# A change to a kernel

A Trainium2 kernel in raw Bass. Each change is traced through the code before it is run; then its result is given, and at the end why.

## The inputs

From the reference program:

~~~python
kernel_name = 'mk_vit_tower_d1_tok_img768_r4_92568a'
~~~

The reference program's inputs, by name, type and shape:

~~~text
x: float32 [16, 3, 64, 64]
L0_tok_W0: float32 [64, 48]
L0_tok_b0: float32 [64]
L0_tok_W1: float32 [64, 192]
L0_tok_b1: float32 [64]
L0_tok_W2: float32 [64, 768]
L0_tok_b2: float32 [64]
L0_tok_Wf: float32 [192, 192]
L0_tok_bf: float32 [192]
L0_tok_idx0: int32 [4096]
L0_tok_idx1: int32 [1024]
L0_tok_idx2: int32 [256]
L0_attn_w_inp: float32 [1, 192, 576]
L0_attn_b_inp: float32 [576]
L0_attn_w_out: float32 [1, 192, 192]
L0_attn_b_out: float32 [192]
L0_attn_omega: float32 [16, 16]
L0_ffn_v_w: float32 [192]
L0_ffn_v_b: float32 []
L0_ffn_gate_w: float32 [192, 8]
L0_ffn_gate_b: float32 [8]
L0_ffn_w1: float32 [8, 192, 768]
L0_ffn_b1: float32 [8, 768]
L0_ffn_w2: float32 [8, 768, 192]
L0_ffn_b2: float32 [8, 192]
L0_ffn_out_w: float32 [2, 192]
L0_ffn_out_b: float32 [192]
L0_ffn_bk_scale: float32 [192]
~~~

## The kernel

This version passes the check below. Parts that the changes do not touch are left out, as marked.

~~~python
from contextlib import ExitStack
import numpy as np
import concourse.bass as bass
from concourse import mybir
F32, F32R, BF16 = mybir.dt.float32, mybir.dt.float32r, mybir.dt.bfloat16
U32, I32 = mybir.dt.uint32, mybir.dt.int32
ALU = mybir.AluOpType
ACT = mybir.ActivationFunctionType
AX = mybir.AxisListType.X
P = 128
B, T, D = 16, 256, 192
NT = B * T // P
TJ = T // P
KH = D // 2
EMB = 64
H, DH, NF = 12, 16, 16
HW = NF + 1
# ... lines 18 to 20 left out
HC = H // 2
NE, FF = 8, 768
GP = 5 * (NE + 1)
TW = 2 * P
REGION = B * T + TW
NSLOT = NE * REGION + TW
XW = D + EMB
NTILE = (2 * B * T + NE * (TW - 1)) // TW
# ... lines 29 to 43 left out
def wait_apart(eng, sem, value):
    eng.wait_ge(sem, value)
    eng.nop(nofuse=True)
def tokens_block(nc, a, keep, c, h_dram, x2_dram, tbl_dram):
    with ExitStack() as ctx:
        sb = lambda n, s, d=F32: ctx.enter_context(nc.sbuf_tensor("t_" + n, s, d))
        sem = lambda n: ctx.enter_context(nc.semaphore(n))
        ident_r, ew1 = keep["ident_r"], keep
        ident, made = ident_r[:].bitcast(F32), sb("made", [P, P])
        lent = keep["w2s"][:].rearrange("p n u d -> p (n u d)").bitcast(F32)
        at = [0]
# ... lines 55 to 63 left out
        t1 = borrow(96, B, 2, 64)
# ... lines 65 to 70 left out
        w1 = sb("w1", [96, 2, EMB])
        w2 = sb("w2", [48, 16, EMB])
        bias = sb("bias", [P, 3])
        up2 = sb("up2", [P, TJ, 16])
        top = sb("top", [P, B, EMB])
        wf02 = sb("wf02", [P, D])
# ... lines 77 to 86 stand in the diff
        raw = hs.rearrange("p b j d -> p (b j d)").rearrange("p (n r f) -> p n r f", n=2, r=RING)
        raw_a, raw_b = raw[:, 0], raw[:, 1]
        bank = [ctx.enter_context(nc.psum_tensor(f"tk{i}", [P, 512], F32)) for i in range(8)]
        idx_in, params_in, up1_in, top_in = sem("idx_in"), sem("params_in"), sem("up1_in"), sem("top_in")
        got1, got2, got0 = sem("got1"), sem("got2"), [sem(f"got0_{t}") for t in range(TJ)]
        const_ready, zeros_ready = sem("ident_ready"), sem("zeros_ready")
# ... lines 93 to 105 stand in the diff
        def wait_out(eng, *which):
            for par in range(2):
                n = [number[g] for g in which if number[g] % 2 == par]
                if n:
                    eng.wait_ge(group_out[par], max(n) // 2 + 1)
        @block.sync
        def _(sp):
            sp.dma_start(idx[:], a["idx"].bitcast(U32)).then_inc(idx_in, 16)
            for dst, src in ((w2[:], a["w2"]), (w1[:], a["w1"]), (bias[:], a["tok_b"]), (up2[:], a["up2"]),
                             (wf02[0:EMB], a["wf"][0:EMB]), (wf02[EMB:P], a["wf"][2 * EMB:]),
                             (wf1[0:EMB], a["wf"][EMB:2 * EMB]), (wf1[EMB:EMB + 1], a["bf"])):
                sp.dma_start(dst, src).then_inc(params_in, 16)
            sp.dma_start(top[0:EMB], a["w0_b0"].unsqueeze(1).broadcast_to([EMB, B, EMB])).then_inc(top_in, 16)
            sp.dma_start(fine[EMB:P], a["up1"].unsqueeze(1).broadcast_to([EMB, B, T])).then_inc(up1_in, 16)
            sp.wait_ge(pads_ready, 3)
            sp.dma_start(tbl_dram.rearrange("(p n) c -> p (n c)", p=P), pads[:].rearrange("p n c -> p (n c)")).then_inc(pads_out, 16)
            sp.dma_start(x2_dram[B * T:].rearrange("(j p) c -> p j c", j=2), no_row[:].unsqueeze(1).broadcast_to([P, 2, XW])).then_inc(pads_out, 16)
            of_expert = lambda rows, e: a["ew1"][rows, 2 * e:2 * e + 2].rearrange("k u f -> k (u f)")
            for e in range(NE):
                if e == RING:
                    sp.wait_ge(omega_zero, 1)
# ... lines 127 to 133 stand in the diff
                    sp.wait_ge(w1_low, 2 * (e - RING + 1))
                sp.dma_start(raw_a[:, e % RING], of_expert(slice(0, P), e)).then_inc(raw_in[e % RING], 16)
                for r in (0, EMB):
                    sp.dma_start(raw_b[r:r + EMB, e % RING], of_expert(slice(P, D), e)).then_inc(raw_in[e % RING], 16)
            h_half = h_dram.rearrange("p b (j d) -> p b j d", j=TJ)
            for t in range(TJ):
                for q in range(B // 4):
# ... lines 141 to 143 left out
                    if t and q == 1:
                        sp.wait_ge(h_out[0], 16 * (B // 4))
                        sp.wait_ge(h_out[1], 16)
                        sp.dma_start(c["hb"][:, 0], h_half[:, 0]).then_inc(c["h_in"], 16)
            sp.wait_ge(pads_out, 32)
        @block.gpsimd
        def _(pool):
            nc.gpsimd.memset(made[:], 0.0).then_inc(const_ready, 1)
            pool.wait_ge(const_ready, 1)
            nc.gpsimd.affine_select(out=made[:], in_=made[:], compare_op=ALU.not_equal, fill=1.0, base=0,
                                    pattern=[[-1, P]], channel_multiplier=1).then_inc(const_ready, 1)
            pool.wait_ge(const_ready, 2)
            nc.gpsimd.tensor_copy(ident_r[:], made[:]).then_inc(const_ready, 1)
            nc.gpsimd.iota(pad_id[:], [[1, NSLOT // P]], base=0, channel_multiplier=NSLOT // P).then_inc(pad_id_ready, 1)
# ... lines 158 to 166 left out
            nc.gpsimd.memset(top[EMB:P], 0.0).then_inc(zeros_ready, 1)
            pool.wait_ge(zeros_ready, 1)
            nc.gpsimd.memset(o1[EMB:EMB + 1], 1.0).then_inc(zeros_ready, 1)
# ... lines 170 to 180 left out
            g.iota(c["eight"][:], [[1, NE]], base=0, channel_multiplier=0,
                   allow_small_or_imprecise_dtypes=True).then_inc(const_made, 1)
            g.iota(c["region"][:], [[REGION, NE]], base=0, channel_multiplier=0,
                   allow_small_or_imprecise_dtypes=True).then_inc(const_made, 1)
# ... lines 185 to 188 left out
            g.affine_select(out=causal[:], in_=causal[:], compare_op=ALU.is_ge, fill=0.0, base=0,
                            pattern=[[1, P]], channel_multiplier=-1).then_inc(const_shaped, 1)
            g.affine_select(out=before[:], in_=before[:], compare_op=ALU.is_gt, fill=0.0, base=0,
                            pattern=[[1, P]], channel_multiplier=-1).then_inc(const_shaped, 1)
            g.affine_select(out=block_mask[:], in_=block_mask[:], compare_op=ALU.is_ge, fill=0.0, base=0,
                            pattern=[[-NF, HC], [0, VW]], channel_multiplier=1).then_inc(const_shaped, 1)
            g.affine_select(out=own_head[:, 0:1], in_=own_head[:, 0:1], compare_op=ALU.is_gt, fill=0.0, base=half,
                            pattern=[[0, 1]], channel_multiplier=-1).then_inc(const_shaped, 1)
            g.affine_select(out=own_head[:, 1:2], in_=own_head[:, 1:2], compare_op=ALU.is_ge, fill=0.0, base=-half,
                            pattern=[[0, 1]], channel_multiplier=1).then_inc(const_shaped, 1)
            pool.wait_ge(const_shaped, 5)
            g.affine_select(out=block_mask[:], in_=block_mask[:], compare_op=ALU.is_gt, fill=0.0, base=NF,
                            pattern=[[NF, HC], [0, VW]], channel_multiplier=-1).then_inc(const_cut, 1)
            pool.wait_ge(const_cut, 1)
        @block.tensor
        def _(pe):
            pe.wait_ge(const_ready, 3)
            for n, (what, k) in enumerate(groups):
                ps = bank[n % 8]
# ... lines 208 to 220 left out
                elif what == "p2":
# ... lines 222 to 224 left out
                    for j in range(16):
                        last = pe.matmul(ps[EMB:P, 0:B * 16], w2[:, j], v[:, j % 2, j // 2], start=j == 0, stop=j == 15)
                elif what == "p1":
                    wait_out(pe, ("t1", 2), ("t1", 3))
# ... lines 229 to 239 stand in the diff
                        wait_out(pe, ("p2", 0), ("p1", 0), ("p1", 1))
                        pe.wait_ge(top_in, 16)
                        pe.wait_ge(zeros_ready, 2)
                    for m in range(2):
                        b, cut = 2 * k + m, slice(m * D, (m + 1) * D)
                        pe.matmul(ps[0:EMB, cut], top[:, b], wf02[:], start=True, stop=True)
                        last = pe.matmul(ps[EMB:P, cut], o1[:, b * 64:(b + 1) * 64], wf1[:], start=True, stop=True)
# ... lines 247 to 253 left out
                else:
                    t, n2 = k // 8, k % 8
                    if k == 0:
                        pe.wait_ge(up1_in, 16)
                    wait_out(pe, ("t0", 4 * t + n2 // 2), ("mix", n2))
                    for m in range(2):
# ... lines 260 to 267 stand in the diff
                ps = bank[n % 8]
                for e in weights_before.get((what, k), ()):
                    weights(e)
                if what == "t1" and k == par and par == 0:
                    eng.wait_ge(got1, 16 * 8)
                    copy(r1[:], g1[:].rearrange("p j b q -> p b j q")).then_inc(regrouped1, 1)
                if what == "t0" and k % 4 == (par - number[("t0", k - k % 4)]) % 2:
                    t, half = k // 4, slice(8 * par, 8 * par + 8)
                    if t == 0:
                        eng.wait_ge(params_in, 16 * 8)
                        copy(r0[:, par, :, 48:], up2[:, par].unsqueeze(1).broadcast_to([P, B, 16])).then_inc(up2_spread, 1)
                    eng.wait_ge(got0[t], 16 * 16)
                    copy(r0[:, t, half, 0:48].rearrange("p b (j e) -> p b j e", e=3),
                         g0[:, t].rearrange("p j (b e) -> p b j e", e=3)[:, half]).then_inc(regrouped0, 1)
                eng.wait_ge(group_done, n + 1)
                if what == "t2":
                    ins = copy(t2[:, 2 * k:2 * k + 2].rearrange("q b j p -> q (b j p)"), ps[0:48, :])
                elif what == "t1":
                    ins = copy(t1[:, 4 * k:4 * k + 4].rearrange("q b j p -> q (b j p)"), ps[0:96, :])
                elif what == "p2":
                    eng.wait_ge(params_in, 16 * 8)
                    eng.wait_ge(zeros_ready, 1)
                    ins = add_bias(top[EMB:P, :, 48:], ps[EMB:P, 0:B * 16].rearrange("e (b t) -> e b t", b=B), bias[EMB:P, 2:3])
                elif what == "p1":
# ... lines 292 to 298 stand in the diff
                    t, n4 = k // 4, k % 4
                    ins = copy(fine[0:EMB, 4 * n4:4 * n4 + 4, t * P:(t + 1) * P], ps[0:EMB, :].rearrange("q (b p) -> q b p", b=4))
                else:
                    t, n2 = k // 8, k % 8
                    if k < 2:
                        eng.wait_ge(w1_low, 2 * NE)
                    ins = copy(hs[:, 2 * n2:2 * n2 + 2, t], ps[:, 0:2 * D].rearrange("p (b d) -> p b d", b=2))
                ins.then_inc(group_out[par], 1)
        @block.vector
        def _(dve):
            dve.memset(omega, 0.0).then_inc(omega_zero, 1)
            dve.wait_ge(pad_id_ready, 1)
            dve.tensor_scalar(pads[:, :, 0].bitcast(I32), pad_id[:], TW - 1, B * T, ALU.bitwise_and, ALU.bitwise_or).then_inc(pads_ready, 1)
# ... lines 312 to 314 left out
            def low_parts(e):
                dve.wait_ge(w1_high, 2 * e + 1)
                dve.tensor_tensor(w1l[:, e], raw_a[:, e % RING], w1h[:, e].bitcast(F32), ALU.subtract).then_inc(w1_low, 1)
                dve.wait_ge(w1_high, 2 * e + 2)
                dve.tensor_tensor(w1s[EMB:P, e], raw_b[EMB:P, e % RING], w1s[EMB:P, e].bitcast(F32), ALU.subtract
                                  ).then_inc(w1_low, 1)
# ... lines 321 to 333 stand in the diff
                act.wait_ge(raw_in[e % RING], 48 * (e // RING + 1))
# ... lines 335 to 342 stand in the diff
    w2s = keep["w2s"]
    out_tokens = out[0:B * T].rearrange("(b j p) d -> b p j d", j=TJ, p=P)
    x2_tokens = x2_dram[0:B * T].rearrange("(b j p) d -> b p j d", j=TJ, p=P)
    NP = H // 2
    CF = HC * NF
    CV = HC * VW
    with ExitStack() as ctx:
        sb = lambda n, s, d=F32: ctx.enter_context(nc.sbuf_tensor("a_" + n, s, d))
        raw = sb("raw", [P, UT, D])
        ps = lambda n, s: ctx.enter_context(nc.psum_tensor("a_" + n, s, F32))
        sem = lambda n: ctx.enter_context(nc.semaphore(n))
        causal, before, ones, block_mask, own_head = (c[n] for n in ("causal", "before", "ones", "block_mask", "own_head"))
        eps_col, eight, region, minus_half, entry = (c[n] for n in ("eps_col", "eight", "region", "minus_half", "entry"))
        wqkv, w_out, w_gate, h_out = c["wqkv"], c["w_out"], c["w_gate"], c["h_out"]
# ... lines 357 to 364 stand in the diff
        feat = [sb(f"feat{j}", [P, 2 * H, NF]) for j in range(TJ)]
        split = [sb(f"split{j}", [P, 2 * H, 3, NF], F32R) for j in range(TJ)]
        values = sb("values", [P, 2, TJ * H + 1, VW])
        qb_t = sb("qb_t", [CF, NP, TJ, 2, P], F32R)
        kf_t = sb("kf_t", [CF, NP, T], F32R)
# ... lines 370 to 374 left out
        att = sb("att", [P, TJ, D])
# ... lines 376 to 378 left out
        xn2_t = sb("xn2_t", [KH + 1, 2, T])
        best, where = sb("best", [P, TJ, NE]), sb("where", [P, TJ, NE], U32)
        gap, prob, total = sb("gap", [P, TJ]), sb("prob", [P, TJ]), sb("total", [P, TJ])
        pick, sel = sb("pick", [P, 2, TJ, NE]), sb("sel", [P, 2, TJ, NE])
# ... lines 383 to 394 stand in the diff
        past = FA[0:1, 512:512 + NTILE * NE].rearrange("p (n e) -> p n e", e=NE)
# ... lines 396 to 402 stand in the diff
            scattered h2_stored x2_stored cleared tail rstd1_ready rstd2_ready norm_step att_step
            raw_in high low table_set count_done table_step table_ready""".split()
        s = {n: sem("b_" + n) for n in names}
# ... lines 406 to 422 left out
        def _(sp):
# ... lines 424 to 426 left out
            def emit(i, one, two, tail, choice):
# ... lines 428 to 436 left out
                if one:
                    if not (fixed(i) and i == 0):
                        wait_apart(sp, s["low"], i)
                    sp.dma_start(raw[:], a["ew2"][:, bass.ds(i, 1)].rearrange("k u f d -> k (u f) d")).then_inc(s["raw_in"], 16)
                if tail:
                    wait_apart(sp, s["h2_ready"], i - 1)
                    sp.dma_start(out_tokens[bass.ds(i - 2, 1)].rearrange("b p j d -> (b p) j d"),
                                 hb[:, (i + 2) % 4]).then_inc(s["h2_stored"], 16)
                    wait_apart(sp, s["xn2_ready"], i - 1)
                    rows = x2_tokens[bass.ds(i - 2, 1)].rearrange("b p j d -> (b p) j d")
                    sp.dma_start(rows[:, :, 0:D], xn2[:]).then_inc(s["x2_stored"], 16)
                    sp.dma_start(rows[:, :, D:XW], xn2[:, :, P:D]).then_inc(s["x2_stored"], 16)
# ... lines 449 to 452 left out
        def _(pool):
            g = nc.gpsimd
# ... lines 455 to 466 stand in the diff
                pool.wait_ge(s[ready], 2 * b + 1)
                g.tensor_tensor(out[:], var_eps[ready][:], minus_half[:], ALU.pow).then_inc(s[ready], 1)
            def low_part(i, j):
                wait_apart(pool, s["hi_ready"], 4 * i + 2 * j + 2)
                for n, c in ((0, 1), (1, 2)):
                    own = slice(n * H, (n + 1) * H)
# ... lines 473 to 482 stand in the diff
                        out=tbl_dram, in_=entry[:, k, j], in_offset=None,
                        out_offset=bass.IndirectOffsetOnAxis(ap=slot[:, k, j:j + 1], axis=0)
                    ).then_inc(s["scattered"], 16)
            def emit(i, one, two, tail, choice):
# ... lines 487 to 498 left out
                if one:
                    low_part(i, 0)
                    wait_apart(pool, s["high"], i + 1)
                    v = lambda c: w2s[:, bass.ds(i, 1), :, c * D:(c + 1) * D].rearrange("k u f d -> k (u f) d")
                    g.tensor_tensor(v(1), raw[:], v(0).bitcast(F32), ALU.subtract).then_inc(s["low"], 1)
                    if not (fixed(i) and i == B - 1):
# ... lines 505 to 510 stand in the diff
            part, seg, col = first.ap
# ... lines 512 to 518 stand in the diff
                    for j in range(TJ):
                        last = pe.transpose(dst[0:KH, c * T + j * P:c * T + (j + 1) * P],
                                            src[:, j, c * KH:(c + 1) * KH], ident[:])
                return last
            def emit(i, one, two, tail, choice):
# ... lines 524 to 542 left out
                def average(n):
                    j, g = n // NG, n % NG
                    if n == 0:
                        if not fixed(i) or i >= 2:
                            pe.wait_ge(s["att_ready"], i - 1)
                        pe.wait_ge(s["v_out"], i)
                    o = j * 2 * P + g * GH * VW
                    pe.wait_ge(s["s_out"], 6 * b + n + 1)
                    for r in range(GH):
                        h = j * H + g * GH + r
                        own_and_zeros = values[:, (i + 1) % 2, h:TJ * H + 1:TJ * H - h]
                        last = pe.matmul(beside(o + r * VW), masked[n % 2][:, r],
# ... lines 555 to 565 stand in the diff
                                         split[j][:, H + 2 * n:H + 2 * n + 2].rearrange("p h c f -> p (h c f)"),
                                         ident_r[:], start=True, stop=True)
                    last.then_inc(s["kT_done"], 1)
# ... lines 569 to 574 left out
                def turn_att():
                    pe.wait_ge(s["att_ready"], i - 1)
                    pe.wait_ge(s["kT_out"], TJ * known(i))
                    turn(R[2], att).then_inc(s["attT_done"], 1)
# ... lines 579 to 596 left out
                def turn_second():
                    pe.wait_ge(s["xn2_ready"], i - 1)
                    pe.wait_ge(s["v_out"], known(i + 1))
                    if not one:
                        pe.wait_ge(s["kT_out"], TJ * B)
                    turn(R[3], xn2).then_inc(s["xn2T_done"], 1)
# ... lines 603 to 649 left out
                    prefix()
                if one:
                    pe.wait_ge(s["xn_ready"], i + 1)
# ... lines 653 to 659 stand in the diff
                    project()
                if one:
                    pe.wait_ge(s["xnT_out"], i + 1)
                    qk(0)
                if one:
# ... lines 665 to 673 stand in the diff
                if one:
                    qk(1)
                if two:
# ... lines 677 to 688 left out
                if one:
# ... lines 690 to 692 left out
                    pe.wait_ge(s["v_out"], i + 1)
                    pe.wait_ge(s["lo_ready"], 4 * i + 2)
                    turn_keys(0)
                if one:
                    pe.wait_ge(s["shift_done"], TJ * (i + 1))
# ... lines 698 to 731 left out
        def _(act):
            def emit(i, one, two, tail, choice):
                b = i - 1
                def features(j):
                    act.wait_ge(s["shift_done"], TJ * i + j + 1)
                    act.activation(feat[j][:], feat[j][:], ACT.Exp).then_inc(s["exp_done"], 1)
                    act.wait_ge(s["exp_done"], 4 * i + 2 * j + 1)
                    act.activation(feat[j][:], feat[j][:], ACT.Identity, bias=eps_col[:, 0:1]).then_inc(s["exp_done"], 1)
# ... lines 740 to 761 left out
                def ratio(b):
                    act.wait_ge(s["gap_ready"], b + 1)
                    act.activation(prob[:], gap[:], ACT.Exp).then_inc(s["prob_ready"], 1)
                if tail:
                    act.wait_ge(s["attT_done"], i - 1)
                    act.copy(att_t[0:KH].rearrange("d c t -> d (c t)"), R[2][0:KH]).then_inc(s["attT_out"], 1)
                if fixed(i) and i == B + 1:
# ... lines 769 to 775 stand in the diff
                    act.copy(values[:, i % 2, 0:TJ * H, 0:DH], R[3][:, 0:TJ * D].rearrange("p (h d) -> p h d", d=DH)
                             ).then_inc(s["v_out"], 1)
                    features(0)
                if tail:
                    act.wait_ge(s["xn2T_done"], i - 1)
                    act.copy(xn2_t[0:KH].rearrange("d c t -> d (c t)"), R[3][0:KH]).then_inc(s["xn2T_out"], 1)
# ... lines 782 to 788 left out
                if one:
# ... lines 790 to 793 left out
                    act.copy(qf_t[:], FA[0:CF, NP * P:(NP + 2) * P].rearrange("p (c t) -> p c t", c=2)).then_inc(s["qf_out"], 1)
            sched(act, emit)
        @block.vector
        def _(dve):
            v = nc.vector
            v.memset(count[:], 0.0).then_inc(s["cleared"], 1)
            def norm_stats(src, stats, mv, sem_name, b):
                for j in range(TJ):
                    v.bn_stats(stats[:, j], src[:, j]).then_inc(s[sem_name], 1)
                wait_apart(dve, s[sem_name], 5 * b + 2)
                for j in range(TJ):
                    v.bn_aggr(mv[:, j], stats[:, j]).then_inc(s[sem_name], 1)
            def norm_apply(src, mv, rstd, dst, sem_name, done, rstd_ready, b):
                dve.wait_ge(s[rstd_ready], 2 * (b + 1))
                for j in range(TJ):
                    v.tensor_scalar(dst[:, j], src[:, j], mv[:, j, 0:1], rstd[:, j:j + 1], ALU.subtract, ALU.mult
                                    ).then_inc(s[done if j else sem_name], 1)
            def bc(ap, n):
                return ap.unsqueeze(2).broadcast_to([P, ap.shape[1], n])
            def stats1(b):
                wait_apart(dve, s["h_in"], 16 * (b + 1))
                norm_stats(hb[:, b % 4], stats, mv, "norm_step", b)
            def apply1(b):
# ... lines 817 to 823 stand in the diff
                dve.wait_ge(s["qk_done"], TJ * i + j + 1)
                v.tensor_reduce(top[:], sc[:, :, 0:NF], AX, ALU.max).then_inc(s["top_done"], 1)
                dve.wait_ge(s["top_done"], n + 1)
                v.tensor_reduce(top_k[:], top[:, H:], AX, ALU.max).then_inc(s["top_done"], 1)
                v.tensor_tensor(shift[:, 0:H], sc[:, 0:H, NF], top[:, 0:H], ALU.add).then_inc(s["top_done"], 1)
                dve.wait_ge(s["top_done"], n + 3)
                v.tensor_scalar(shift[:, H:], sc[:, H:, NF], top_k[:, 0:1], None, ALU.add).then_inc(s["top_done"], 1)
                dve.wait_ge(s["top_done"], n + 4)
                if not (fixed(i) and i == 0):
# ... lines 833 to 838 stand in the diff
                    dve.wait_ge(s["av_done"], 6 * (i - 1) + n - 1)
                v.tensor_tensor(masked[n % 2], S[n % 2][:], causal[:].unsqueeze(1).broadcast_to([P, GH, P]), ALU.mult
                                ).then_inc(s["s_out"], 1)
            def emit(i, one, two, tail, choice):
                more = one and not (fixed(i) and i == B - 1)
# ... lines 844 to 867 left out
                    take_state(i - 1)
                if two:
# ... lines 870 to 875 stand in the diff
                    feature_scores(i, 0)
                if two:
# ... lines 878 to 880 left out
                if one:
# ... lines 882 to 898 left out
            def take_state(b):
                dve.wait_ge(s["state_done"], b + 1)
                if not fixed(b) or b >= 1:
                    dve.wait_ge(s["av_done"], 6 * (b - 1) + 2)
                v.tensor_tensor(state[:], M[0:CF, 0:2 * CV].rearrange("p (c x) -> p c x", c=2),
                                block_mask[:].rearrange("p h v -> p (h v)").unsqueeze(1).broadcast_to([CF, 2, CV]),
                                ALU.mult).then_inc(s["state_out"], 1)
            def normalise(b):
# ... lines 907 to 910 left out
                v.tensor_scalar(by_j, ab[:, :, :, DH], EPS_F * NF, None, ALU.add).then_inc(s["att_step"], 1)
# ... lines 912 to 1002 left out
def experts_block(nc, a, keep, x2_dram, tbl_dram, out, v_dram, run_dram):
    ident_r, pot, ex_i, row_i = keep["ident_r"], keep["pot"], keep["ex_i"], keep["row_i"]
    ident = ident_r[:].bitcast(F32)
# ... lines 1006 to 1013 left out
    KP = KT // 2
    HOLD = (20, 27)
    with ExitStack() as ctx:
        sb = lambda n, s, d=F32: ctx.enter_context(nc.sbuf_tensor("e_" + n, s, d))
        ps = lambda n, s: ctx.enter_context(nc.psum_tensor("e_" + n, s, F32))
        sem = lambda n: ctx.enter_context(nc.semaphore(n))
# ... lines 1020 to 1027 left out
        at = [0]
# ... lines 1029 to 1035 left out
        xh, xl = sb("xh", [P, 2, TW], F32R), sb("xl", [P, TW], F32R)
# ... lines 1037 to 1053 left out
        raw_b2, scale, spec_bias = y[:, 1, 0], y[:, 1, 1], y[:, 2, 0]
# ... lines 1055 to 1076 left out
        def _(sp):
            for i in range(NTILE):
# ... lines 1079 to 1103 left out
                at = sp.value_load(row_i[0:1, i:i + 1], min_val=0, max_val=NE * REGION)
# ... lines 1105 to 1108 left out
        def _(pool):
# ... lines 1110 to 1122 left out
            def add_spectrum(n):
                pool.wait_ge(s["spec_ready"], n + 1)
                for k in range(0, KP, KP // 2):
                    at = n * KP + k
# ... lines 1127 to 1149 left out
        def _(pe):
            pe.transpose(Y[0:NT, 0, 0:P], pot[:].rearrange("p b j -> p (b j)"), ident[:]).then_inc(s["pot_done"], 1)
            pe.wait_ge(s["pot_ready"], 1)
            def turn(i, at, nth):
                pe.wait_ge(x_in[at], 32 * (nth + 1))
                if not (isinstance(i, int) and i == 0):
                    pe.wait_ge(s["x_low"], 2 * i)
                for c in range(2):
                    for j in range(2):
                        last = pe.transpose(XT[:, c, j * P:(j + 1) * P], x[:, at, j, c * P:(c + 1) * P], ident[:])
                last.then_inc(s["x_turned"], 1)
            def first(i, par):
# ... lines 1162 to 1212 left out
        def _(act):
# ... lines 1214 to 1217 left out
            def high(i):
# ... lines 1219 to 1222 left out
            def emit(i, front, back_):
                if front:
# ... lines 1225 to 1227 left out
                    for f in range(FT):
                        act.wait_ge(s["hid_done"], FT * i + f + 1)
                        act.activation(hid[:, f], HID[:, f % 4, f // 4], ACT.Gelu_apprx_tanh,
                                       bias=b1[:, bass.ds(e, 1), f]).then_inc(s["hid_ready"], 1)
# ... lines 1232 to 1249 left out
        def _(dve):
            g = nc.vector
            def low_x(i):
                dve.wait_ge(s["x_high"], i + 1)
                if i:
                    dve.wait_ge(s["hid_done"], FT * i)
                g.tensor_tensor(xl[:], XT[:, 0], xh[:, 0].bitcast(F32), ALU.subtract).then_inc(s["x_low"], 1)
                g.tensor_tensor(xl1[:], XT[:, 1], xh[:, 1].bitcast(F32), ALU.subtract).then_inc(s["x_low"], 1)
# ... lines 1258 to 1340 left out
            def spec_rows(n, first, last):
# ... lines 1342 to 1344 left out
                base = n_chain[0]
                n_chain[0] += last - first
                for k in range(first, last):
                    dve.wait_ge(s["chain_step"], base + k - first + 1)
                    ins = g.scalar_tensor_tensor(out=spec[:, k], in0=w_spec[:, 1], scalar=green[:, 1, n * KP + k:n * KP + k + 1],
# ... lines 1350 to 1397 left out
            g.tensor_tensor(raw_b2, raw_b2, spec_bias, ALU.add).then_inc(s["b2_step"], 1)
# ... lines 1399 to 1401 left out
            g.tensor_tensor(b2[32:32 + NE], raw_b2[32:32 + NE], b2[32:32 + NE].bitcast(F32), ALU.subtract).then_inc(s["b2_low"], 1)
            for i in range(NTILE + 1):
                if i < NTILE:
                    for f in range(0, FT, 2):
                        dve.wait_ge(s["hid_high"], 3 * i + f // 2 + 1)
                        g.tensor_tensor(hl[:, f:f + 2].rearrange("p f t -> p (f t)"), hid[:, f:f + 2].rearrange("p f t -> p (f t)"),
                                        hh[:, f:f + 2].rearrange("p f t -> p (f t)").bitcast(F32), ALU.subtract).then_inc(s["hid_low"], 1)
                        if f == 0 and i + 1 < NTILE:
                            low_x(i + 1)
                if i > 0:
                    for j in range(2):
                        dve.wait_ge(s["low_ready"], 2 * (i - 1) + j + 1)
                        own = y[:, (i - 1) % YR, j]
                        g.scalar_tensor_tensor(out=own, in0=Y[:, j, 0:D], scalar=tag[:, (i - 1) % TR, j, 1:2], in1=own,
                                               op0=ALU.mult, op1=ALU.add).then_inc(s["y_ready"], 1)
# ... lines 1417 to 1421 left out
def vit_layer(nc, a, out):
# ... lines 1423 to 1426 left out
    with ExitStack() as ctx:
        sb = lambda n, s: ctx.enter_context(nc.sbuf_tensor(n, s, F32))
        ident_r = ctx.enter_context(nc.sbuf_tensor("ident", [P, P], F32R))
# ... lines 1430 to 1433 left out
        ex_i, row_i = (ctx.enter_context(nc.sbuf_tensor(n, [1, NTILE], I32)) for n in ("ex_i", "row_i"))
        keep = dict(ident_r=ident_r, count=count, pot=pot, w2s=w2s, ex_i=ex_i, row_i=row_i, **w1)
        with ExitStack() as inner:
            sb = lambda n, s, d=F32: inner.enter_context(nc.sbuf_tensor("c_" + n, s, d))
            c = dict(causal=sb("causal", [P, P], BF16), before=sb("before", [P, P], BF16), ones=sb("ones", [P, P], BF16),
# ... lines 1439 to 1445 stand in the diff
            tokens_block(nc, a, keep, c, h_dram, x2_dram, tbl_dram)
            attention_block(nc, a, keep, c, h_dram, out, x2_dram, tbl_dram)
        experts_block(nc, a, keep, x2_dram, tbl_dram, out, v_dram, run_dram)
def layouts(i):
    c = np.ascontiguousarray
# ... lines 1451 to 1458 left out
    o["w0_b0"] = c(np.concatenate([i["L0_tok_W0"], np.repeat(i["L0_tok_b0"][:, None], 16, 1)], 1))
    o["w1"] = c(i["L0_tok_W1"].T.reshape(2, KH, EMB).transpose(1, 0, 2))
    o["w2"] = c(i["L0_tok_W2"].T.reshape(16, 48, EMB).transpose(1, 0, 2))
    o["tok_b"] = c(np.tile(np.stack([i[f"L0_tok_b{n}"] for n in range(3)], 1), (2, 1)))
    o["wf"] = c(i["L0_tok_Wf"].T)
    o["bf"] = i["L0_tok_bf"].reshape(1, D)
# ... lines 1465 to 1475 stand in the diff
    o["omega_t"] = c(i["L0_attn_omega"].T)
    o["ew1"] = i["L0_ffn_w1"].transpose(1, 0, 2).reshape(D, UNITS, UF)
    o["ew2"] = i["L0_ffn_w2"].reshape(NE, FF // P, P, D).transpose(2, 0, 1, 3).reshape(P, UNITS, UT, D)
    o["eb1_t"], o["eb2"] = i["L0_ffn_b1"].reshape(NE, FF // P, P).transpose(2, 0, 1), i["L0_ffn_b2"]
    o["out_wb"] = np.concatenate([i["L0_ffn_out_w"], i["L0_ffn_out_b"][None]])
    o["bk_scale"] = i["L0_ffn_bk_scale"].reshape(1, D)
    return {n: c(v) for n, v in o.items()}
# ... lines 1483 to 1489 stand in the diff
    out = nc.dram_tensor("result", (B * T + TW, D), F32, kind="ExternalOutput").ap()
    vit_layer(nc, a, out)
    r = run_bass_kernel_spmd(nc, [{"in_" + n: v for n, v in arrays.items()}], core_ids=[0])
    return r.results[0]["result"][0:B * T].reshape(B, T, D)
~~~

## The check

Each version is built for the chip and then run in the instruction-level simulator with its race detector on. The run must end, and the outputs must be finite and agree with the reference within bounds. A version can fail by a data race, a semaphore race, a deadlock, NaN or inf, wrong values, a read of memory that it has not written, or a refusal by the build. The simulator fills memory that was never written with NaN and refuses most reads of bytes that still belong to an earlier tile.

## Change 1, to the kernel above

~~~diff
--- before.py
+++ after.py
@@ -77,10 +77,13 @@
         wf1 = sb("wf1", [EMB + 1, D])
         o1 = sb("o1", [EMB + 1, B * 64])
         mix = sb("mix", [P, B, D])
-        early = mix[:].rearrange("p b d -> p (b d)")[0:KH]
-        wqk_t = early[:, 0:4 * (D + 1)].rearrange("p (n d) -> p n d", n=4)
-        omega = early[:, 4 * (D + 1):4 * (D + 1) + HC * HW].rearrange("p (h f) -> p h f", h=HC)
-        omega_sum = early[:, 4 * (D + 1) + HC * HW:4 * (D + 1) + HC * HW + HC]
+        QW = 2 * P + EMB
+        early = mix[:].rearrange("p b d -> p (b d)")
+        wqk_t = early[0:KH, 0:4 * QW].rearrange("p (n d) -> p n d", n=4)
+        omega = early[0:KH, 4 * QW:4 * QW + HC * HW].rearrange("p (h f) -> p h f", h=HC)
+        omega_sum = early[0:KH, 4 * QW + HC * HW:4 * QW + HC * HW + HC]
+        raw_v = early[:, 2048:2048 + 3 * D].rearrange("p (n d) -> p n d", n=3)
+        wqkv, QK = c["wqkv"], 2 * H * HW
         pad_id, pads, no_row = sb("pad_id", [P, NSLOT // P], I32), sb("pads", [P, NSLOT // P, 2]), sb("no_row", [P, XW])
         w1h, w1l, w1s = (ew1[n][:].rearrange("p (e u) f -> p e (u f)", e=NE) for n in ("w1h", "w1l", "w1s"))
         RING = 4
@@ -93,13 +96,14 @@
         regrouped0, regrouped1, up2_spread = sem("regrouped0"), sem("regrouped1"), sem("up2_spread")
         group_done, group_out = sem("group_done"), [sem("group_out_v"), sem("group_out_a")]
         att_in, omega_zero, omega_ready = sem("att_in"), sem("omega_zero"), sem("omega_ready")
+        split_step = sem("split_step")
         const_made, const_shaped, const_cut, eps_ready = sem("const_made"), sem("const_shaped"), sem("const_cut"), sem("eps_ready")
         h_out = c["h_out"]
         raw_in, w1_high, w1_low = [sem(f"raw_in{n}") for n in range(RING)], sem("w1_high"), sem("w1_low")
         pad_id_ready, pads_ready, pads_out = sem("pad_id_ready"), sem("pads_ready"), sem("pads_out")
         block = ctx.enter_context(nc.Block())
         groups = [("t2", k) for k in range(8)] + [("t1", k) for k in range(4)] + \
-            [("p2", 0), ("p1", 0), ("p1", 1), ("fold", 0), ("fold", 1)] + [("mix", k) for k in range(8)]
+            [("fold", 0), ("p1", 0), ("fold", 1), ("p1", 1), ("fold", 2), ("p2", 0)] + [("mix", k) for k in range(8)]
         for t in range(TJ):
             groups += [("t0", 4 * t + k) for k in range(4)] + [("h", 8 * t + k) for k in range(8)]
         number = {g: n for n, g in enumerate(groups)}
@@ -127,7 +131,8 @@
                     for h in range(HC):
                         sp.dma_start(omega[h * NF:(h + 1) * NF, h, 0:NF], a["omega_t"]).then_inc(att_in, 16)
                     sp.dma_start(wqk_t, a["wqk_t"]).then_inc(att_in, 16)
-                    for dst, src in ((c["wqkv"][:, :, 2 * H * HW:], a["wv"]), (c["w_out"][:], a["w_out"]), (c["w_gate"][:], a["w_gate"])):
+                    sp.dma_start(raw_v, a["wv"]).then_inc(att_in, 16)
+                    for dst, src in ((c["w_out"][:], a["w_out"]), (c["w_gate"][:], a["w_gate"])):
                         for rows in (slice(0, KH), slice(KH, KH + 1)):
                             sp.dma_start(dst[rows], src[rows]).then_inc(att_in, 16)
                 if e >= RING:
@@ -229,11 +234,11 @@
                     for j in range(2):
                         last = pe.matmul(ps[0:EMB, :], w1[:, j], t1[:, 8 * k:8 * k + 8, j], start=j == 0, stop=j == 1)
                 elif what == "fold":
-                    rows = KH + k
-                    pe.wait_ge(att_in, 16 * (HC + 7))
+                    pe.wait_ge(att_in, 16 * (HC + 6))
                     pe.wait_ge(omega_ready, 1)
                     for m in range(4):
-                        last = pe.matmul(ps[0:rows, m * HC * HW:(m + 1) * HC * HW], wqk_t[:, m, k * KH:k * KH + rows],
+                        first = (0, P, P + EMB)[k]
+                        last = pe.matmul(ps[:, m * HC * HW:(m + 1) * HC * HW], wqk_t[:, m, first:first + P],
                                          omega.rearrange("d h f -> d (h f)"), start=True, stop=True)
                 elif what == "mix":
                     if k == 0:
@@ -260,8 +265,8 @@
                         b = 2 * n2 + m
                         last = pe.matmul(ps[:, m * D:(m + 1) * D], fine[:, b, t * P:(t + 1) * P], mix[:, b], start=True, stop=True)
                 last.then_inc(group_done, 1)
-        weights_before = {("t1", 0): (0,), ("t1", 1): (0,), ("p2", 0): range(1, NE), ("p1", 0): range(1, NE)}
-        def copy_out(eng, par, copy, add_bias, scale, weights):
+        weights_before = {("t1", 0): (0,), ("t1", 1): (0,), ("fold", 0): range(1, NE), ("p1", 0): range(1, NE)}
+        def copy_out(eng, par, copy, add_bias, split_weights, weights):
             for n, (what, k) in enumerate(groups):
                 if n % 2 != par:
                     continue
@@ -292,7 +297,7 @@
                     eng.wait_ge(params_in, 16 * 8)
                     ins = add_bias(o1[0:EMB, k * 512:(k + 1) * 512], ps[0:EMB, :], bias[0:EMB, 1:2])
                 elif what == "fold":
-                    ins = scale(c["wqkv"][0:KH + k, k, 0:2 * H * HW], ps[0:KH + k, 0:2 * H * HW], float(DH) ** -0.25)
+                    ins = split_weights(k, ps)
                 elif what == "mix":
                     ins = copy(mix[:, 2 * k:2 * k + 2].rearrange("p b d -> p (b d)"), ps[:, 0:2 * D])
                 elif what == "t0":
@@ -321,13 +326,25 @@
             def low_and_omega(e):
                 low_parts(e)
                 if e == NE - 1:
-                    dve.wait_ge(att_in, 16 * (HC + 7))
+                    dve.wait_ge(att_in, 16 * (HC + 6))
                     dve.tensor_reduce(omega_sum, omega[:, :, 0:NF], AX, ALU.add).then_inc(omega_zero, 1)
                     dve.wait_ge(omega_zero, 2)
                     dve.tensor_scalar(omega[:, :, NF], omega_sum, 0.5, None, ALU.mult).then_inc(omega_ready, 1)
+            def split_weights(k, ps):
+                high = (0, 2, 3)[k]
+                rows = (slice(0, P), slice(EMB, P), slice(96, 97))[k]
+                low = 1 if k == 0 else high
+                folded = float(DH) ** -0.25
+                dve.tensor_scalar(wqkv[:, high, 0:QK], ps[:, 0:QK], folded, None, ALU.mult).then_inc(split_step, 1)
+                dve.tensor_copy(wqkv[:, high, QK:], raw_v[:, k]).then_inc(split_step, 1)
+                dve.wait_ge(split_step, 3 * k + 2)
+                dve.tensor_tensor(wqkv[rows, low, QK:], raw_v[rows, k], wqkv[rows, high, QK:].bitcast(F32), ALU.subtract
+                                  ).then_inc(split_step, 1)
+                return dve.scalar_tensor_tensor(out=wqkv[rows, low, 0:QK], in0=ps[rows, 0:QK], scalar=folded,
+                                                in1=wqkv[rows, high, 0:QK].bitcast(F32), op0=ALU.mult, op1=ALU.subtract)
             copy_out(dve, 0, lambda o, i: dve.tensor_copy(o, i),
-                     lambda o, i, s: dve.tensor_scalar(o, i, s, None, ALU.add),
-                     lambda o, i, f: dve.tensor_scalar(o, i, f, None, ALU.mult), low_and_omega)
+                     lambda o, i, s: dve.tensor_scalar(o, i, s, None, ALU.add), split_weights, low_and_omega)
+            dve.wait_ge(split_step, 9)
         @block.scalar
         def _(act):
             def high_parts(e):
@@ -335,8 +352,7 @@
                 act.copy(w1h[:, e], raw_a[:, e % RING]).then_inc(w1_high, 1)
                 act.copy(w1s[:, e], raw_b[:, e % RING]).then_inc(w1_high, 1)
             copy_out(act, 1, lambda o, i: act.copy(o, i),
-                     lambda o, i, s: act.activation(o, i, ACT.Identity, bias=s),
-                     lambda o, i, f: act.mul(o, i, f), high_parts)
+                     lambda o, i, s: act.activation(o, i, ACT.Identity, bias=s), None, high_parts)
 def attention_block(nc, a, keep, c, h_dram, out, x2_dram, tbl_dram):
     ident_r, count, pot = keep["ident_r"], keep["count"], keep["pot"]
     ident = ident_r[:].bitcast(F32)
@@ -357,8 +373,8 @@
         hb = c["hb"]
         stats, mv, rstd1 = sb("stats", [P, TJ, 6]), sb("mv", [P, TJ, 2]), sb("rstd1", [P, TJ])
         var_eps = {n: sb("var_eps_" + n, [P, TJ]) for n in ("rstd1_ready", "rstd2_ready")}
-        xn = sb("xn", [P, TJ, D])
-        xn_t = sb("xn_t", [KH + 1, 2, T])
+        xn = sb("xn", [P, TJ, XW])
+        xh, xl = sb("xh", [P, 2, T], F32R), sb("xl", [P, 2, T], F32R)
         top = sb("top", [P, 2 * H])
         top_k = sb("top_k", [P, 1])
         shift = sb("shift", [P, 2 * H])
@@ -383,12 +399,12 @@
         chosen = sb("chosen", [P, TJ, NE], BF16)
         slot_e = sb("slot_e", [P, TJ, NE])
         ex_i, row_i = keep["ex_i"], keep["row_i"]
-        sheet = sb("sheet", [1, 448])
+        sheet = feat[0][0:1].rearrange("p h f -> p (h f)")
         PAD = NE // 2
-        table = [sheet[:, 32 * n:32 * n + NE] for n in range(4)]
+        table = [sheet[:, NE * n:NE * (n + 1)] for n in range(4)]
         n_of, tiles_i, tiles_f, jump = table[0], table[1].bitcast(I32), table[2], table[3]
-        sums = [sheet[:, 128 + 32 * n:128 + 32 * n + PAD + NE] for n in range(4)]
-        tile_no, ex_f, row_f = (sheet[:, 256 + 64 * n:256 + 64 * n + NTILE] for n in range(3))
+        sums = [sheet[:, 32 + 12 * n:32 + 12 * n + PAD + NE] for n in range(4)]
+        tile_no, ex_f, row_f = (sheet[:, 80 + 40 * n:80 + 40 * n + NTILE] for n in range(3))
         slot, slot_f = sb("slot", [P, 2, TJ], U32), sb("slot_f", [P, 2, TJ])
         FA, FB = ps("fa", [P, 1024]), ps("fb", [P, 1024])
         R = [FA[:, 0:512], FA[:, 512:1024], FB[:, 0:512], FB[:, 512:1024]]
@@ -396,7 +412,7 @@
         S = [ps(f"s{i}", [P, GH, P]) for i in range(2)]
         AB = ps("ab", [P, 512])
         M = ps("misc", [P, 512])
-        names = """setup xn_ready xnT_done xnT_out qk_done v_done v_out top_done shift_done
+        names = """setup xl_ready xn_ready xnT_done xnT_out qk_done v_done v_out top_done shift_done
             feat_raw exp_done hi_ready lo_ready qT_done kT_done qf_done qT_out kT_out qf_out state_done state_out
             s_done s_out av_done att_ready attT_done attT_out proj_done h2_ready xn2_ready xn2T_done xn2T_out logit_done
             logit_out found gap_ready prob_ready picked chosen_ready counted slots_ready prefix_done place_step rows_ready
@@ -455,12 +471,18 @@
             g.memset(values[:, :, 0:TJ * H, DH:VW], 1.0).then_inc(s["setup"], 1)
             g.memset(values[:, :, TJ * H:], 0.0).then_inc(s["setup"], 1)
             pool.wait_ge(s["setup"], 2)
-            g.memset(xn_t[KH:KH + 1], 1.0).then_inc(s["setup"], 1)
+            constant = att[:].rearrange("p j d -> p (j d)")[EMB:P, 0:T]
+            g.memset(constant, 0.0).then_inc(s["setup"], 1)
             pool.wait_ge(s["setup"], 3)
+            for row in (0, 32):
+                g.memset(constant[row:row + 1], 1.0).then_inc(s["setup"], 1)
+            pool.wait_ge(s["setup"], 5)
+            g.tensor_copy(xl[EMB:P, 1], constant).then_inc(s["setup"], 1)
+            pool.wait_ge(s["setup"], 6)
             g.memset(att_t[KH:KH + 1], 1.0).then_inc(s["setup"], 1)
-            pool.wait_ge(s["setup"], 4)
+            pool.wait_ge(s["setup"], 7)
             g.memset(xn2_t[KH:KH + 1], 1.0).then_inc(s["setup"], 1)
-            pool.wait_ge(s["setup"], 5)
+            pool.wait_ge(s["setup"], 8)
             def rstd(ready, b, mv, out, sem_name, count):
                 wait_apart(pool, s[sem_name], count)
                 g.tensor_scalar(var_eps[ready][:], mv[:, :, 1], EPS_LN, None, ALU.add).then_inc(s[ready], 1)
@@ -473,10 +495,6 @@
                     g.tensor_tensor(split[j][:, own, c], feat[j][:, own], split[j][:, own, 0].bitcast(F32), ALU.subtract
                                     ).then_inc(s["lo_ready"], 1)
             rstd("rstd1_ready", 0, mv, rstd1, "norm_step", 4)
-            for n in range(3):
-                g.memset(sums[n], 0.0).then_inc(s["table_set"], 1)
-            g.iota(tile_no, [[1, NTILE]], base=0, channel_multiplier=0,
-                   allow_small_or_imprecise_dtypes=True).then_inc(s["table_set"], 1)
             def store_slots(j):
                 for k in range(2):
                     pool.indirect_dma_start(
@@ -505,6 +523,11 @@
                         rstd("rstd1_ready", i + 1, mv, rstd1, "norm_step", 5 * (i + 1) + 4)
                     low_part(i, 1)
             sched(pool, emit)
+            pool.wait_ge(s["state_done"], B)
+            for n in range(3):
+                g.memset(sums[n], 0.0).then_inc(s["table_set"], 1)
+            g.iota(tile_no, [[1, NTILE]], base=0, channel_multiplier=0,
+                   allow_small_or_imprecise_dtypes=True).then_inc(s["table_set"], 1)
             pool.wait_ge(s["scattered"], 16 * 4 * B)
         def beside(o):
             first = AB[:, o:o + 2 * VW].rearrange("p (n v) -> p n v", v=VW)
@@ -512,7 +535,7 @@
             return bass.AP(tensor=first.tensor, offset=first.offset, ap=[part, (SPARE - o, 2), seg, col])
         @block.tensor
         def _(pe):
-            pe.wait_ge(s["setup"], 5)
+            pe.wait_ge(s["setup"], 8)
             pe.wait_ge(s["cleared"], 1)
             def turn(dst, src, n=KH):
                 for c in range(2):
@@ -555,11 +578,15 @@
                                          own_and_zeros.unsqueeze(1).broadcast_to([P, 2, 2, VW]),
                                          start=n == 0 and r == 0, stop=True, skip_group_check=True)
                     last.then_inc(s["av_done"], 1)
+                def products(to, j, columns):
+                    rows = slice(j * P, (j + 1) * P)
+                    for n, (x, w) in enumerate(((xh[:, 0], 0), (xh[:, 0], 1), (xh[:, 1], 2), (xl[:, 0], 0), (xl[:, 1], 3))):
+                        if n == 3:
+                            pe.wait_ge(s["xl_ready"], 2 * (i + 1))
+                        last = pe.matmul(to, x[:, rows], wqkv[:, w, columns], start=n == 0, stop=n == 4)
+                    return last
                 def qk(j):
-                    for c in range(2):
-                        last = pe.matmul(R[1 - j][:, 0:2 * H * HW], xn_t[0:KH + c, c, j * P:(j + 1) * P],
-                                         wqkv[0:KH + c, c, 0:2 * H * HW], start=c == 0, stop=c == 1)
-                    last.then_inc(s["qk_done"], 1)
+                    products(R[1 - j][:, 0:2 * H * HW], j, slice(0, 2 * H * HW)).then_inc(s["qk_done"], 1)
                 def turn_keys(j):
                     for n in range(NP):
                         last = pe.matmul(FB[0:CF, n * P:(n + 1) * P],
@@ -653,7 +680,10 @@
                     if not (fixed(i) and i == 0):
                         pe.wait_ge(s["qT_out"], TJ * i)
                         pe.wait_ge(s["qf_out"], i)
-                    turn(R[0], xn).then_inc(s["xnT_done"], 1)
+                    for c in range(2):
+                        for j in range(TJ):
+                            last = pe.transpose(R[0][:, c * T + j * P:c * T + (j + 1) * P], xn[:, j, c * P:(c + 1) * P], ident[:])
+                    last.then_inc(s["xnT_done"], 1)
                 if two:
                     score(2)
                 if tail:
@@ -665,9 +695,7 @@
                     if not (fixed(i) and i == 0):
                         pe.wait_ge(s["kT_out"], TJ * i)
                     for j in range(TJ):
-                        for c in range(2):
-                            last = pe.matmul(R[3][:, j * D:(j + 1) * D], xn_t[0:KH + c, c, j * P:(j + 1) * P],
-                                             wqkv[0:KH + c, c, 2 * H * HW:], start=c == 0, stop=c == 1)
+                        last = products(R[3][:, j * D:(j + 1) * D], j, slice(2 * H * HW, 2 * H * HW + D))
                     last.then_inc(s["v_done"], 1)
                 if two:
                     average_before()
@@ -769,7 +797,7 @@
                     ratio(i - 3)
                 if one:
                     act.wait_ge(s["xnT_done"], i + 1)
-                    act.copy(xn_t[0:KH].rearrange("d c t -> d (c t)"), R[0][0:KH]).then_inc(s["xnT_out"], 1)
+                    act.copy(xh[:].rearrange("d c t -> d (c t)"), R[0]).then_inc(s["xnT_out"], 1)
                     act.wait_ge(s["raw_in"], 16 * (i + 1))
                     act.copy(w2s[:, bass.ds(i, 1), :, 0:D].rearrange("k u f d -> k (u f) d"), raw[:]).then_inc(s["high"], 1)
                     act.wait_ge(s["v_done"], i + 1)
@@ -817,7 +845,13 @@
                 if not (fixed(b) and b == 0):
                     dve.wait_ge(s["xnT_done"], b)
                 dve.wait_ge(s["norm_step"], 5 * b + 4)
-                norm_apply(hb[:, b % 4], mv, rstd1, xn, "norm_step", "xn_ready", "rstd1_ready", b)
+                dve.wait_ge(s["rstd1_ready"], 2 * (b + 1))
+                for j in range(TJ):
+                    for at, columns in ((D, slice(P, D)), (0, slice(0, D))):
+                        h1 = hb[:, b % 4, j, columns]
+                        last = v.tensor_scalar(xn[:, j, at:at + h1.shape[1]], h1, mv[:, j, 0:1], rstd1[:, j:j + 1],
+                                               ALU.subtract, ALU.mult)
+                    last.then_inc(s["xn_ready" if j else "norm_step"], 1)
             def feature_scores(i, j):
                 sc = R[1 - j][:, 0:2 * H * HW].rearrange("p (h f) -> p h f", f=HW)
                 n = 8 * i + 4 * j
@@ -833,6 +867,11 @@
                     dve.wait_ge(s["lo_ready"], 4 * (i - 1) + 2 * j + 2)
                     dve.wait_ge(s["qf_done" if j else "state_done"], i)
                 v.tensor_tensor(feat[j][:], sc[:, :, 0:NF], bc(shift[:], NF), ALU.subtract).then_inc(s["shift_done"], 1)
+            def low_x(i):
+                dve.wait_ge(s["xnT_out"], i + 1)
+                v.tensor_tensor(xl[:, 0], R[0][:, 0:T], xh[:, 0].bitcast(F32), ALU.subtract).then_inc(s["xl_ready"], 1)
+                v.tensor_tensor(xl[0:EMB, 1], R[0][0:EMB, T:2 * T], xh[0:EMB, 1].bitcast(F32), ALU.subtract
+                                ).then_inc(s["xl_ready"], 1)
             def mask(i, n):
                 dve.wait_ge(s["s_done"], 6 * (i - 1) + n + 1)
                 if not (fixed(i) and i == 1) or n >= 2:
@@ -870,6 +909,8 @@
                     mask(i, 1)
                 if choice:
                     place(i - 3)
+                if one:
+                    low_x(i)
                 if tail:
                     project(i - 2)
                 if one:
@@ -1439,7 +1480,7 @@
                      block_mask=sb("block_mask", [HC * NF, HC, VW], BF16), own_head=sb("own_head", [HC * NF, 2]),
                      eps_col=sb("eps_col", [P, 1]), eight=sb("eight", [P, NE]), region=sb("region", [P, NE]),
                      minus_half=sb("minus_half", [P, TJ]), entry=sb("entry", [P, 2, TJ, 2]),
-                     wqkv=sb("wqkv", [KH + 1, 2, 2 * H * HW + D]), w_out=sb("w_out", [KH + 1, 2, D]),
+                     wqkv=sb("wqkv", [P, 4, 2 * H * HW + D], F32R), w_out=sb("w_out", [KH + 1, 2, D]),
                      w_gate=sb("w_gate", [KH + 1, 2, NE + 1]), hb=sb("hb", [P, 4, TJ, D]),
                      h_in=inner.enter_context(nc.semaphore("h_in")),
                      h_out=[inner.enter_context(nc.semaphore(f"h_out{n}")) for n in range(1 + B // 4)])
@@ -1465,11 +1506,14 @@
     o["up1"] = upsampling(64)
     o["up2"] = c(upsampling(16).T.reshape(TJ, P, 16).transpose(1, 0, 2))
     w, b = i["L0_attn_w_inp"][0], i["L0_attn_b_inp"]
-    o["wqk_t"] = c(np.concatenate([w.T, b[:, None]], 1)[:2 * D].reshape(4, KH, D + 1).transpose(1, 0, 2))
+    wb = np.concatenate([w, b[None]])
+    gap = np.zeros((31, 3 * D), np.float32)
+    twice = np.concatenate([wb[:D], wb[P:D], wb[D:], gap, wb[D:], gap])
+    o["wqk_t"] = c(twice[:, :2 * D].T.reshape(4, KH, 2 * P + EMB).transpose(1, 0, 2))
+    o["wv"] = c(np.stack([twice[n:n + P, 2 * D:] for n in (0, P, P + EMB)], 1))
     def halves(w, b):
         n = w.shape[1]
         return np.concatenate([w.reshape(2, KH, n).transpose(1, 0, 2), np.broadcast_to(b, (1, 2, n))], 0)
-    o["wv"] = halves(w[:, 2 * D:], b[2 * D:])
     o["w_out"] = halves(i["L0_attn_w_out"][0], i["L0_attn_b_out"])
     o["w_gate"] = halves(np.concatenate([i["L0_ffn_gate_w"], i["L0_ffn_v_w"][:, None]], 1),
                          np.append(i["L0_ffn_gate_b"], i["L0_ffn_v_b"]))
@@ -1483,7 +1527,7 @@
 def kernel(**inputs):
     import concourse.bacc as bacc
     from concourse.bass_utils import run_bass_kernel_spmd
-    nc = bacc.Bacc("TRN2", target_bir_lowering=False, num_devices=1, dynamic_dma_scratch_size=8192)
+    nc = bacc.Bacc("TRN2", target_bir_lowering=False, num_devices=1, dynamic_dma_scratch_size=4096)
     arrays = layouts({n: np.asarray(v) for n, v in inputs.items()})
     a = {n: nc.dram_tensor("in_" + n, v.shape, mybir.dt.from_np(v.dtype), kind="ExternalInput").ap()
          for n, v in arrays.items()}
~~~

### Trace

**Step 1, the hunks in order.**
- `mix` overlay: `wqk_t` gets pitch QW = 320, `omega` and `omega_sum` move to columns 1280 to 1387, and `raw_v` takes columns 2048 to 2623 on 128 partitions.
- `split_step` is new. `groups` becomes fold0=12, p1_0=13, fold1=14, p1_1=15, fold2=16, p2=17, mix=18 to 25.
- SP: `a["wv"]` goes to `raw_v`. The `att_in` totals change from HC+7 to HC+6.
- PE fold: 128 output rows, three chunks. `weights_before` is keyed on fold 0.
- DVE: `split_weights`, four products of high and low parts into `wqkv`; ACT loses `scale`.
- Attention: `xn` is 256 wide, `xh` and `xl` replace `xn_t`, `sheet` overlays `feat[0]`, and `xl_ready` is new.
- Pool: the constant rows go through `att`, setup counts to 8, and the table memsets move after `sched`.
- PE: `products`, with 128-row transposes. ACT copies to `xh`. DVE gets `apply1` in two column parts and `low_x`.
- `wqkv` becomes [128,4,600] F32R. The host layouts change and the DMA scratch goes from 8192 to 4096.

**Step 2, host rows.** `twice` stacks 192+64+1+31+1+31 = 320 rows, which is QW. Chunk 0 is w[0:128]. Chunk 1, rows 128 to 255, is w[128:192] twice. Chunk 2, rows 192 to 319, is w[128:192], the bias at local row 64, zeros, the bias at local row 96, zeros. `wqk_t` is (96,4,320) and `wv` is (128,3,192). Both match their destinations.

**Step 3, att_in.** The increments are 6 omega, 1 wqk_t, 1 raw_v, 2 w_out, 2 w_gate = 12 = HC+6. Both waits use this total, so neither passes early nor starves.

**Step 4, can the reordered groups deadlock?** PE at fold0 waits for `omega_ready`. DVE makes it in `low_and_omega(7)`, run before DVE's `group_done` wait for n=12. That needs `w1_high` from ACT, whose `high_parts(1..7)` run before its wait for n=13, right after t1 group 11. SP's `w1_low` waits for e≥4 are met by the same pair. There is no cycle in the printed lines. All folds are even (12, 14, 16), hence DVE, so ACT's `None` is never called.

**Step 5, split_weights.** k=0: steps 1 and 2, wait 2, step 3. k=1: 4, 5, wait 5, 6. k=2: 7, 8, wait 8, 9; the final wait is 9. The Trainium skill (VectorE) says the DRAIN does not make a same-engine read-after-write safe; here `dve.wait_ge(split_step, 3 * k + 2)` stands before both subtractions. In k=1 the output overlays `in1` with the identical pattern at rows 64 to 127; in k=2 at row 96. The SBUF inputs of `tensor_tensor` share a start quadrant, and the `scalar_tensor_tensor` has just one PSUM input. Indices 0, 1, 2 and 3 each get 128 rows and all 600 columns, so no NaN row remains in `wqkv`.

**Step 6, does a mix copy overwrite raw_v too soon?** `wait_out` for p2 (17), p1_0 (13) and p1_1 (15) is all odd, so PE waits only on ACT's semaphore ≥ 9. DVE's fold2 may still be running. raw_v[:,2] is columns 2432 to 2623, inside mix k=6 (2304 to 2687), n=24, written by DVE itself behind its wait for `group_done` 25, and group 24 reuses bank 0 of group 16, which is fold2. ACT's mix k=5 (n=23) covers 1920 to 2303, that is raw_v[:,0] and part of raw_v[:,1], last read in fold1 (n=14). Group 22 reuses bank 6 of group 14; the bank-reuse wait of the PE loop lies in lines 208 to 220, left out. If it awaits the group eight earlier, as eight rotating banks require, fold1 is finished before group 22, hence before ACT's n=23. ACT's k=1 and k=3 hit `wqk_t` and `omega`, read last by PE in fold2, before those groups' `group_done`.

**Step 7, p2 on ACT.** It waits for `params_in` and `zeros_ready`, and writes top[64:128] from PSUM with a per-partition bias. Mix 0 waits for count 17//2+1 = 9 on ACT's semaphore, which covers it. The t0 groups start at 26 and the h groups at 30; printed waits derive from `number`.

**Step 8, the algebra of products.** xh0·w0 + xh0·w1 gives the high x rows with high and low weights. xh1 holds x[128:192] twice, because `xn` columns 192 to 255 repeat 128 to 191; w2 holds high then low. xl0·w0 follows, then xl1·w3, whose rows 64 and 96 of `xl` are 1 against bias high and bias low. Only low·low is missing, which is tiny. Widths 408 and 384 fit one bank.

**Step 9, the constant rows.** The memset of partitions 64 to 127 gives setup 3, two row memsets at partitions 64 and 96 give 5, the copy 6, `att_t` 7, `xn2_t` 8. Each dependent op waits, as consecutive Pool instructions need where cores differ, and PE waits for 8. Of xl[:,1], `low_x` writes only rows 0 to 63, so the constants survive.

**Step 10, R[0] and xl over time.** For i=0: transposes fill R[0], ACT copies `xh` (`xnT_out` 1), DVE `low_x(0)` reads R[0] after it and raises `xl_ready` to 2. qk(0) writes R[1] and waits for 2 before its fourth matmul. Could qk(1) start over R[0] while DVE reads? qk(0) and v have already passed that wait on the same queue, so no. For i=7 the value is 16, for i=15 it is 32. Rewriting `xh` or `xl` needs xnT_done i+1, behind the earlier qk(1) on PE, whose matmuls complete in program order.

**Step 11, DVE and PE order.** `low_x(i)` stands after `mask(i, 1)` and `place(i-3)`. PE issues the transposes before score(2) and qk(0), and DVE's `project(i-2)` comes after `low_x`. PE's own project needs `attT_out` from ACT, which precedes `xnT_done` handling there. The printed lines show no circle.

**Step 12, apply1.** norm_step gets one increment from j=0 and xn_ready one from j=1, as `norm_apply` gave. The strict FIFO queue of VectorE puts the unsignalled parts ahead of the signalled one. All 256 columns are written, and the WAR wait on `xnT_done` stays.

**Step 13, sheet on feat[0].** NTILE = 10232//256 = 39 ≤ 40; the last column is below 200 of 384. Is feat[0] free? Pool waits for `state_done` B, the same semaphore that lets `feature_scores` rewrite feat[0], and Pool's own low_part reads precede. The table code of DVE is left out; it would deadlock only if it stood before a slot result that Pool still needs in `sched`. `place` feeds Pool without `table_set` in any printed line.

**Step 14, space.** `wqkv` +4800 B, `xn` +512, `xh`/`xl` against `xn_t` +2048, `sheet` −1792, scratch −4096: about +1.5 KiB in attention. The total cannot be formed from the printed lines. The smaller scratch serves small indirect scatters; the Trainium skill gives no figure that this breaks.

**Step 15, weighing.** No certain fault was found. The riskiest new access is `low_x` reading R[0] before qk(1) overwrites it, closed by `pe.wait_ge(s["xl_ready"], 2 * (i + 1))` inside the earlier qk(0). The remaining doubt lies in space, the unseen table code and the unseen bank waits. The forecast is a pass.

Verdict before the run: it passes the check (chance of passing: 79 in 100).

### Result

The version passed the check. It also gave the right result on a Trainium2 chip.

## Why change 1 passed

A near version failed with a data race:

~~~text
RaceCondition: Single-core race (core 0)
WRITE(t_mix) without proper synchronization with prior op READ(t_mix) which is DVE instruction #38, but this WRITE is only synchronized with DVE instructions through #37.
Prior Instruction I-635 : DVE TensorTensor wait:S[split_step]>=5 out=[dt.float32r@c_wqkv_set+155208:[[2400, 64], [1, 192]]] in=[dt.float32@t_mix_set+198848:[[3072, 64], [1, 192]], dt.float32@c_wqkv_set+155208:[[2400, 64], [1, 192]]] op=AluOpType.subtract  update:S[split_step]++1
Current Instruction I-736 : ACT TensorCopy wait:S[group_done]>=24 out=[dt.float32@t_mix_set+1920:[[3072, 128], [1, 384]]] in=[dt.float32@tk7_set:[[512, 128], [1, 384]]]  update:S[group_out_a]++1
~~~

From that version to this one:

~~~diff
--- before.py
+++ after.py
@@ -338,11 +338,9 @@
                 dve.tensor_scalar(wqkv[:, high, 0:QK], ps[:, 0:QK], folded, None, ALU.mult).then_inc(split_step, 1)
                 dve.tensor_copy(wqkv[:, high, QK:], raw_v[:, k]).then_inc(split_step, 1)
-                dve.wait_ge(split_step, 3 * k + 1)
-                ins = dve.scalar_tensor_tensor(out=wqkv[rows, low, 0:QK], in0=ps[rows, 0:QK], scalar=folded,
-                                               in1=wqkv[rows, high, 0:QK].bitcast(F32), op0=ALU.mult, op1=ALU.subtract)
                 dve.wait_ge(split_step, 3 * k + 2)
                 dve.tensor_tensor(wqkv[rows, low, QK:], raw_v[rows, k], wqkv[rows, high, QK:].bitcast(F32), ALU.subtract
                                   ).then_inc(split_step, 1)
-                return ins
+                return dve.scalar_tensor_tensor(out=wqkv[rows, low, 0:QK], in0=ps[rows, 0:QK], scalar=folded,
+                                                in1=wqkv[rows, high, 0:QK].bitcast(F32), op0=ALU.mult, op1=ALU.subtract)
             copy_out(dve, 0, lambda o, i: dve.tensor_copy(o, i),
                      lambda o, i, s: dve.tensor_scalar(o, i, s, None, ALU.add), split_weights, low_and_omega)
@@ -481,5 +479,7 @@
             pool.wait_ge(s["setup"], 5)
             g.tensor_copy(xl[EMB:P, 1], constant).then_inc(s["setup"], 1)
+            pool.wait_ge(s["setup"], 6)
             g.memset(att_t[KH:KH + 1], 1.0).then_inc(s["setup"], 1)
+            pool.wait_ge(s["setup"], 7)
             g.memset(xn2_t[KH:KH + 1], 1.0).then_inc(s["setup"], 1)
             pool.wait_ge(s["setup"], 8)
~~~

The place most easily broken is the overlay of `raw_v` on `mix`. `raw_v[:, 1]` is columns 2240 to 2431, and ACT's copy for mix k=5 (n=23) writes 1920 to 2303, so 2240 to 2303 are shared. Only one signal frees those columns: the group increment `ins.then_inc(group_out[par], 1)`, put on the instruction that `split_weights` returns.

In the near version the returned `ins` was the `scalar_tensor_tensor`, issued before the `tensor_tensor` that reads `raw_v[rows, k]`. The message names the pair: I-635, DVE #38, waits for `split_step` 5, so k=1, and reads offset 198848 = 64·3072 + 2240. I-736 writes from 1920 and is ordered with DVE only through #37, likely that `scalar_tensor_tensor`.

Here the `tensor_tensor` comes first and `return dve.scalar_tensor_tensor(` carries the increment, so the signal follows both `raw_v` readers. The path to ACT likely runs through PE's reuse of bank 6 (group 14, then 22); that wait is not printed.

The rule, from code and message: a completion signal frees a buffer only if it is on, or after, the last reader. VectorE being strict FIFO comes from the Trainium skill. No chip result is given for the near version.

The trace in hindsight. The forecast was right. Step 6 decided it: it found the overlap of mix k=5 with `raw_v[:, 1]` and followed the order back to fold1. It left a gap, since "fold1 is finished before group 22" was taken without asking which DVE instruction carries the group increment; that position is the difference that bears on the reported race. The two versions also differ in the wait for `split_step` at `3 * k + 1`, which is gone, and in Pool's added waits for `setup` 6 and 7, which do not touch `mix`. Step 15 then named `low_x` over R[0] as the riskiest access, not the `raw_v` read. Step 6 rests on an unprinted bank wait, step 13 on unprinted table code, step 14 on a total that cannot be formed. The pass settles space, deadlock and the table overlay for the build and simulator; the chip result was also right.

To carry over. When a change returns or signals one of several instructions and an overlaid buffer is reused on that signal, check that no reader of the buffer is issued after the signalled instruction on that engine.
